# A change to a kernel

A Trainium2 kernel in raw Bass. Each change is traced through the code before it is run; then its result is given, and at the end why.

## The inputs

From the reference program:

~~~python
kernel_name = 'mk_audio_tower_d1_tok_audfeat1024_r4_31e672'
~~~

The reference program's inputs, by name, type and shape:

~~~text
x: float32 [32, 375, 80]
L0_tok_W1: float32 [640, 256]
L0_tok_b1: float32 [256]
L0_tok_W2: float32 [256, 256]
L0_tok_b2: float32 [256]
L0_tok_gamma: float32 [256]
L0_tok_beta: float32 [256]
L0_attn_kernel: float32 [3, 16, 256, 64]
L0_attn_WO: float32 [1, 1024, 256]
L0_ffn_shared_up: float32 [1, 256, 1024]
L0_ffn_shared_down: float32 [1, 1024, 256]
L0_ffn_routed_up: float32 [8, 256, 1024]
L0_ffn_routed_down: float32 [8, 1024, 256]
L0_ffn_router_w: float32 [256, 8]
~~~

## The kernel

This version passes the check below. Parts that the changes do not touch are left out, as marked.

~~~python
from contextlib import ExitStack
import concourse.bass as bass
from concourse import mybir
ALU = mybir.AluOpType
ACT = mybir.ActivationFunctionType
F32 = mybir.dt.float32
F32R = mybir.dt.float32r
I32 = mybir.dt.int32
U32 = mybir.dt.uint32
AX = mybir.AxisListType.X
P = 128
EPS = 1e-5
HI, LO = 0, 1
PASSES = ((HI, HI), (HI, LO), (LO, HI))
# ... lines 15 to 21 left out
def ge(eng, s, value):
    if not (isinstance(value, int) and value <= 0):
# ... lines 24 to 27 left out
def newton(eng, step, y, h, t, consts):
    unit, half3 = (c.broadcast_to([y.shape[0], y.shape[1]]) for c in consts)
    if step == 1:
        return eng.tensor_tensor(y, y, unit, ALU.mult)
    k = (step - 2) % 4
# ... lines 33 to 39 left out
def audio_tower_kernel(nc, x, W1, b1, W2, b2, gamma, beta, qkv_w, WO, sh_up, sh_down, rt_up, rt_down, router_w, out):
# ... lines 41 to 50 left out
    NG = B // GB
    N = GB * TP
# ... lines 53 to 56 left out
    F = sh_up.shape[2]
    FC = F // P
# ... lines 59 to 62 left out
    ln_out = nc.dram_tensor("ln_out", (NG, P, 2, MC * N), F32).ap()
# ... lines 64 to 70 left out
    with ExitStack() as ctx:
        def sb(c, name, shape, dt=F32):
            return c.enter_context(nc.sbuf_tensor(name, shape, dt))
# ... lines 74 to 78 left out
        wA = sb(ctx, "wA", [P, 2, 4096], F32R)
# ... lines 80 to 89 left out
        gcols = lambda g: bass.ds(g * N, N)
        with ExitStack() as c:
# ... lines 92 to 102 left out
            t1 = sb(c, "t1", [P, MC, N])
            t1s = sb(c, "t1s", [P, 2, MC, N], F32R)
# ... lines 105 to 201 left out
            def _(pe):
# ... lines 203 to 210 left out
                def layer1(g, m):
# ... lines 212 to 214 left out
                    for tap, (q, s) in enumerate(TAPS):
                        if g == 0 and m == 0:
                            pe.wait_ge(w_lo, tap + 1)
                        for wp, dp in PASSES:
                            ins = pe.matmul(l1_ps[:, m, 0:N], w1[:, wp, tap, m * P:(m + 1) * P],
# ... lines 220 to 222 left out
                def layer2(g):
# ... lines 224 to 226 left out
                    for m in range(MC):
                        ge(pe, l2_relu, (g - 1) * MC + (m + 1))
                        k = 0
                        for q in range(MC):
                            for wp, dp in PASSES:
                                ins = pe.matmul(l2_ps[:, m, 0:N], w2[:, wp, q, m * P:(m + 1) * P], t1s[:, dp, q, :],
# ... lines 233 to 251 left out
            def _(act):
                def turned_hi(g, b):
# ... lines 254 to 256 left out
                    act.activation(grp[g % 2][:, HI, :, b, 0:FG], tr_ps[:, b % 2, 0:3, 0:FG], ACT.Copy).then_inc(grp_hi, 1)
                def relu1(g, m):
                    ge(act, l1_split, (g - 1) * MC + (m + 1))
                    act.wait_ge(l1_done, g * MC + (m + 1))
                    act.activation(t1[:, m, :], l1_ps[:, m, 0:N], ACT.Relu, bias=b1c[:, m:m + 1]).then_inc(l1_relu, 1)
                def relu2(g, m):
                    act.wait_ge(l2_done, g * MC + (m + 1))
                    act.activation(hT[:, m, gcols(g)], l2_ps[:, m, 0:N], ACT.Relu, bias=b2c[:, m:m + 1]
                                   ).then_inc(l2_relu, 1)
                def attn_part(k):
                    act.wait_ge(attn_in[k % 4], 16 * (1 if k < 4 else 1 + ATTN_LOADS[k]))
                    w = (wA, wB)[k // 4]
                    act.activation(w[:, HI, quarter(k)], raw_w[:, quarter(k)], ACT.Copy).then_inc(attn_hi, 1)
# ... lines 270 to 275 left out
                for i, part in enumerate(W_PARTS):
                    act.wait_ge(w_in[i], 32 if i == 1 else 16)
                    for q in part:
                        to = w1[:, HI, q, :] if q < 5 else w2[:, HI, q - 5, :]
# ... lines 280 to 297 left out
            def _(dve):
                def turned_lo(g, b):
                    dve.wait_ge(grp_hi, g * GB + (b + 1))
                    dve.tensor_tensor(grp[g % 2][:, LO, :, b, 0:FG], tr_ps[:, b % 2, 0:3, 0:FG],
                                      grp[g % 2][:, HI, :, b, 0:FG], ALU.subtract).then_inc(grp_lo, 1)
                def split1(g, m):
                    ge(dve, l2_done, g * MC)
                    dve.wait_ge(l1_relu, g * MC + (m + 1))
                    dve.tensor_copy(t1s[:, HI, m, :], t1[:, m, :]).then_inc(l1_hi, 1)
                    dve.wait_ge(l1_hi, g * MC + (m + 1))
                    dve.tensor_tensor(t1s[:, LO, m, :], t1[:, m, :], t1s[:, HI, m, :], ALU.subtract
# ... lines 309 to 313 left out
                def attn_part(k):
                    dve.wait_ge(attn_hi, k + 1)
                    w = (wA, wB)[k // 4]
                    dve.tensor_tensor(w[:, LO, quarter(k)], raw_w[:, quarter(k)], w[:, HI, quarter(k)], ALU.subtract
# ... lines 318 to 321 left out
                for q in range(7):
                    dve.wait_ge(w_hi, q + 1)
                    to, hi_part = ((w1[:, i, q, :] if q < 5 else w2[:, i, q - 5, :]) for i in (LO, HI))
                    dve.tensor_tensor(to, raw_s[:, q, :], hi_part, ALU.subtract).then_inc(w_lo, 1)
# ... lines 326 to 351 left out
                for step in range(1, ROOT_STEPS):
                    chain.then(newton(dve, step, bn_scale[:, :], bn_t[:, 0, :], bn_t[:, 1, :], root_consts(P)))
# ... lines 354 to 356 left out
                chain.then(dve.tensor_tensor(bn_shift[:, :], bet[:, :], bn_shift[:, :], ALU.subtract))
        hs = [sb(ctx, "hs%d" % i, [P, MC, N]) for i in (1, 2)]
# ... lines 359 to 365 left out
        sx = sb(ctx, "sx", [P, 2, MC, N], F32R)
        split2 = sb(ctx, "split2", [P, 2, MC, N], F32R)
# ... lines 368 to 375 left out
        both = sb(ctx, "both", small)
# ... lines 377 to 414 left out
        with ExitStack() as c:
            NU = 2 * NJ
            VW = 2 * P
            xg = sb(c, "xg", [P, 2, MC, N], F32R)
            qT = sb(c, "qT", [P, 2, N])
            kT = sb(c, "kT", [P, 2, N])
# ... lines 421 to 463 left out
            def number(g, tile, back=0):
# ... lines 465 to 468 left out
                if not isinstance(g, int):
                    return (g - 1) * size["middle"] + (before + series["middle"].index(tile) + 1 - back * size["middle"])
                g -= back
                if g < 0:
                    return series["start"].index(tile) + 1
                if g == 0:
                    return size["start"] + series["first"].index(tile) + 1
                if g < NG - 1:
                    return before + (g - 1) * size["middle"] + series["middle"].index(tile) + 1
                before += (NG - 2) * size["middle"]
                if g == NG - 1:
                    return before + series["last"].index(tile) + 1
                return before + size["last"] + series["drain"].index(tile) + 1
# ... lines 482 to 498 left out
            def logits_tile(pe, g, n):
                pe.wait_ge(ln[1]["lo"], n * MC + MC)
                begin(pe, g, "logits")
                for b in range(GB):
                    for m in range(MC):
                        to = pj_ps[0:TP, 1, b * 2 * E:(b + 1) * 2 * E]
                        pe.matmul(to, split2[:, HI, m, b * TP:(b + 1) * TP], rw_s[:, m, :, :].rearrange("p s e -> p (s e)"),
                                  start=(m == 0), stop=False)
                        ins = pe.matmul(to[:, 0:E], split2[:, LO, m, b * TP:(b + 1) * TP], rw_s[:, m, HI, :],
                                        start=False, stop=(m == 1))
                ins.then_inc(filled[1], 1)
            def rank_tile(pe, g, n):
# ... lines 511 to 513 left out
                pe.matmul(to[:, 0:GB * E], before_w[:, :], both[0:SL, :, :].rearrange("p b e -> p (b e)"),
                          start=True, stop=False)
                for k in range(1, GB):
                    pe.matmul(to[:, k * E:GB * E], ones_w[:, :],
                              both[0:SL, 0:GB - k, :].rearrange("p b e -> p (b e)"), start=False, stop=(k == GB - 1))
                for b in range(GB):
                    ins = pe.matmul(to[:, GB * E:(GB + 1) * E], ones_w[:, :], both[0:SL, b, :],
                                    start=(b == 0), stop=(b == GB - 1))
                ins.then_inc(filled[1], 1)
            def take_rows(act, g, i, r, n, x):
                act.wait_ge(filled[0], number(g, "p%d%d" % (i + 1, r)))
                if r == 0 and not (isinstance(n, int) and n == 0):
# ... lines 526 to 528 left out
            def hi(act, g, i, m, n):
                act.wait_ge(filled[m], number(g, "z%d%d" % (i + 1, m)))
                if i == 0:
                    for b in range(2):
                        if m == 0 and not (isinstance(g, int) and g < 0):
                            act.wait_ge(filled[b], number(g, "v3%d" % (2 + b)))
                elif m == 0 and not (isinstance(n, int) and n == 0):
# ... lines 536 to 538 left out
                act.activation(to[:, HI, m, :], pj_ps[:, m, 0:N], ACT.Copy).then_inc(ln[i]["hi"], 1)
# ... lines 540 to 562 left out
            def root(eng, i, n):
                for step in range(1, ROOT_STEPS):
                    eng.wait_ge(ln[i]["chain"], n * LN_STEPS + 3 + step)
                    newton(eng, step, row_r[i][:, :], row_h[i][:, :], row_t[i][:, :], root_consts(TP)).then_inc(ln[i]["chain"], 1)
            def normalise(dve, g, i, n, x, to):
                dve.wait_ge(ln[i]["chain"], n * LN_STEPS + LN_STEPS)
                if to is x_rows and not (isinstance(n, int) and n == 0):
# ... lines 570 to 572 left out
                for b in range(GB):
                    ins = dve.tensor_scalar(to[:, b, :], x[:, b, :], row_mv[i][:, b, 0:1], row_r[i][:, b:b + 1],
                                            ALU.subtract, ALU.mult)
                ins.then_inc(ln[i]["out"], 1)
            def lo(dve, i, m, n):
                dve.wait_ge(ln[i]["hi"], n * MC + (m + 1))
                to, z = (xg, split2)[i], pj_ps[:, m, 0:N]
                dve.tensor_tensor(to[:, LO, m, :], z, to[:, HI, m, :], ALU.subtract
                                  ).then_inc(*((taken[m], 1) if i == 0 else (ln[1]["lo"], 1)))
            def keep(dve, m, n):
                dve.tensor_tensor(hT[:, m, gcols(n)], hs[1][:, m, :], pj_ps[:, m, 0:N], ALU.add).then_inc(taken[m], 1)
            R_STEPS = 11
            R_AFTER = {"max": 1, "shift": 2, "recip": 3, "scale": 4, "top": 5, "index": 6, "expert": 7, "masks": 8,
                       "both": 9, "pick": 10, "slots": 11}
            wide = lambda a: a.unsqueeze(2).broadcast_to(small)
            def route(dve, n, step, at=None):
                done = lambda ins: ins.then_inc(r_chain, 1)
                if step in R_AFTER:
                    dve.wait_ge(r_chain, n * R_STEPS + R_AFTER[step])
                if step == "copy":
                    done(dve.tensor_reduce(ex[:, :, :], at, AX, ALU.add))
                elif step == "max":
                    done(dve.tensor_reduce(row_mx[:, :], ex[:, :, :], AX, ALU.max))
                elif step == "shift":
                    dve.tensor_tensor(ex[:, :, :], ex[:, :, :], wide(row_mx[:, :]), ALU.subtract
                                      ).then_inc(logits_shifted, 1)
                elif step == "sum":
                    dve.wait_ge(logits_exp, n + 1)
                    done(dve.tensor_reduce(row_sum[:, :], ex[:, :, :], AX, ALU.add))
                elif step == "recip":
                    done(dve.reciprocal(row_sum[:, :], row_sum[:, :]))
                elif step == "scale":
                    done(dve.tensor_tensor(ex[:, :, :], ex[:, :, :], wide(row_sum[:, :]), ALU.mult))
                elif step == "top":
# ... lines 607 to 610 left out
                elif step == "index":
# ... lines 612 to 615 left out
                elif step == "expert":
                    done(dve.tensor_copy(idx[:, :, :], top_i[:, :, 0:2]))
                elif step == "masks":
# ... lines 619 to 622 left out
                elif step == "both":
                    dve.tensor_tensor(both[:, :, :], mask[:, 0, :, :], mask[:, 1, :, :], ALU.add).then_inc(masks_done, 1)
                elif step == "rank":
                    ranks = at[:, 0:GB * E].rearrange("p (b e) -> p b e", e=E)
                    done(dve.tensor_tensor(rank[:, :, :], ranks, next_row[:, :].unsqueeze(1).broadcast_to(small), ALU.add))
                elif step == "pick":
# ... lines 629 to 631 left out
                elif step == "slots":
# ... lines 633 to 637 left out
            def take_ranks(dve, g, n):
                dve.wait_ge(filled[1], number(g, "rank"))
                route(dve, n, "rank", pj_ps[0:TP, 1, 0:(GB + 1) * E])
# ... lines 641 to 643 left out
            def take_logits(dve, g, n):
                dve.wait_ge(filled[1], number(g, "logits"))
                route(dve, n, "copy", pj_ps[0:TP, 1, 0:GB * 2 * E].rearrange("p (b s e) -> p b e s", b=GB, s=2))
# ... lines 647 to 674 left out
            def _(sp):
# ... lines 676 to 679 left out
                sp.dma_start(raw2[:, 2048:4096].rearrange("p (c n) -> p c n", c=FC),
# ... lines 681 to 690 left out
            def _(pe):
# ... lines 692 to 702 left out
                def qk_tile(g, tile):
# ... lines 704 to 706 left out
                    for m in range(MC):
                        for wp, dp in PASSES:
                            at = m * 2048 + t * 1024 + j * P
                            ins = pe.matmul(pj_ps[:, t, 0:N], wA[:, wp, at:at + P], xg[:, dp, m, :],
# ... lines 711 to 743 left out
                def output(g, j, ms=range(MC)):
# ... lines 745 to 747 left out
                    for m in ms:
                        for k, (wp, dp) in enumerate(PASSES):
                            at = 2048 + j * HD + m * P
                            ins = pe.matmul(y_ps[:, m, 0:N], wB[:, wp, at:at + P],
# ... lines 752 to 824 left out
            def _(act):
                def take(g, tile):
                    act.wait_ge(filled[0], number(g, tile))
                def take_q(g, j, n):
                    take(g, "q%d" % j)
                    ge(act, scores_done, n * NJ + (j - 1))
                    act.activation(qT[:, j % 2, :], pj_ps[:, 0, 0:N], ACT.Copy).then_inc(taken[0], 1)
# ... lines 832 to 836 left out
                def normalise_batch(n):
                    if not (isinstance(n, int) and n == 0):
                        act.wait_ge(filled[0], number(n - 1, "p11", back=1))
                    for m in range(MC):
                        ins = act.activation(hs[0][:, m, :], hT[:, m, gcols(n)], ACT.Identity,
                                             bias=bn_shift[:, m:m + 1], scale=bn_scale[:, m:m + 1])
                    ins.then_inc(affine, 1)
                def affine_in_place(n):
                    act.wait_ge(affine, n + 1)
                    for m in range(MC):
                        ins = act.activation(hT[:, m, gcols(n)], hT[:, m, gcols(n)], ACT.Identity,
                                             bias=bn_shift[:, m:m + 1], scale=bn_scale[:, m:m + 1])
                    ins.then_inc(in_place, 1)
                def exps(g, u):
                    act.wait_ge(shifted, g * NU + (u + 1))
                    act.activation(prob[:, u % 4, :, 0:SL], prob[:, u % 4, :, 0:SL], ACT.Exp, scale=SCALE
# ... lines 853 to 857 left out
                def take_o(g, j):
                    act.wait_ge(pv_done, g * NJ + (j + 1))
                    ge(act, wo_done, g * NJ + (j - 1))
                    act.activation(oT[:, j % 2, HI, :, :].rearrange("p b t -> p (b t)"), o_ps[:, 0:N], ACT.Copy
# ... lines 862 to 904 left out
                def shared_hi(q):
# ... lines 906 to 908 left out
                    act.activation(wA[:, HI, cols], raw2[:, cols], ACT.Copy).then_inc(sh_hi, 1)
# ... lines 910 to 925 left out
            def _(dve):
                def take(g, tile):
                    dve.wait_ge(filled[1], number(g, tile))
                def take_k(g, j, n):
                    take(g, "k%d" % j)
                    ge(dve, scores_done, n * NJ + (j - 1))
                    dve.tensor_copy(kT[:, j % 2, :], pj_ps[:, 1, 0:N]).then_inc(taken[1], 1)
# ... lines 933 to 937 left out
                def add(n):
                    dve.wait_ge(wo_done, n * NJ + NJ)
                    dve.wait_ge(in_place, n + 1)
                    if not (isinstance(n, int) and n == 0):
                        dve.wait_ge(taken[1], number(n, "z21"))
                    for m in range(MC):
                        ins = dve.tensor_tensor(hs[1][:, m, :], hT[:, m, gcols(n)], y_ps[:, m, 0:N], ALU.add)
                    ins.then_inc(h_added, 1)
                def shift(g, u):
# ... lines 947 to 951 left out
                    dve.tensor_tensor(prob[:, u % 4, :, 0:SL], s4, mx[:, u % 2, :].unsqueeze(2).broadcast_to([TP, 4, SL]),
                                      ALU.subtract).then_inc(shifted, 1)
# ... lines 954 to 959 left out
                def take_o(g, j):
                    dve.wait_ge(o_hi, g * NJ + (j + 1))
                    dve.tensor_tensor(oT[:, j % 2, LO, :, :].rearrange("p b t -> p (b t)"), o_ps[:, 0:N],
                                      oT[:, j % 2, HI, :, :].rearrange("p b t -> p (b t)"), ALU.subtract
                                      ).then_inc(o_lo, 1)
                def routing(s, place, n):
                    plan = {12: ("max", "shift", ""), 13: ("sum", "recip", "scale top"), 14: ("", "", "index expert"),
                            15: ("", "masks both", "pick slots")}
                    for step in plan.get(s, ("", "", ""))[place].split():
                        route(dve, n, step)
# ... lines 970 to 1023 left out
                def shared_lo(q):
                    dve.wait_ge(sh_hi, q + 1)
                    cols = slice(q * 1024, (q + 1) * 1024)
                    dve.tensor_tensor(wA[:, LO, cols], raw2[:, cols], wA[:, HI, cols], ALU.subtract)
# ... lines 1028 to 1042 left out
                    g = NG - 1
                    total(g, NU - 1)
                    take_o(g, NJ - 2)
                    shared_lo(2)
                    shared_lo(3)
                    take_o(g, NJ - 1)
                    add(g)
                run(dve, start, group, drain)
            @block.gpsimd
            def _(pool):
                def group(g, behind, ahead, scattering=True):
                    for u in range(NU):
                        pool.wait_ge(recip_done, g * NU + (u + 1))
                        p = prob[:, u % 4, :, 0:SL]
                        pool.tensor_tensor(p, p, rc[:, u % 2, :].unsqueeze(2).broadcast_to([TP, 4, SL]), ALU.mult
                                           ).then_inc(scaled, 1)
                        if u == 4 and ahead:
                            root(pool, 0, g + 1)
                        if u == 6 and behind:
                            root(pool, 1, g - 1)
                        if scattering and u < GB:
                            scatter(pool, g - 2, 2 * u, x_rows)
                            scatter(pool, g - 2, 2 * u + 1, x_rows)
                def start():
                    pool.memset(prob[:, :, :, :], 0.0).then_inc(ring_zero, 1)
                    pool.memset(zeros[:, :], 0.0).then_inc(ring_zero, 1)
                    pool.memset(before_w[:, :], 1.0).then_inc(ones_set, 1)
                    pool.memset(ones_w[:, :], 1.0).then_inc(tri_set, 1)
                    pool.wait_ge(ones_set, 1)
                    pool.affine_select(out=before_w[:, :], in_=before_w[:, :], compare_op=ALU.is_gt, fill=0.0, base=0,
                                       pattern=[[1, TP]], channel_multiplier=-1).then_inc(tri_set, 1)
                    pool.wait_ge(rw_in, 16)
                    pool.tensor_tensor(rw_s[:, :, HI, :], rw[:, :, :], zero_c[:, 0:1].unsqueeze(2).broadcast_to([P, MC, E]),
                                       ALU.add).then_inc(rw_hi, 1)
                    pool.wait_ge(rw_hi, 1)
                    pool.tensor_tensor(rw_s[:, :, LO, :], rw[:, :, :], rw_s[:, :, HI, :], ALU.subtract).then_inc(rw_lo, 1)
                start()
                group(0, False, True, False)
                group(1, True, True, False)
                with pool.Fori(2, NG - 1) as g:
                    group(g, True, True)
                group(NG - 1, True, False)
        raw_sh.close()
        with ExitStack() as c:
            G1 = 3
            YR = 8
            raw = sb(c, "raw", [P, 4096])
            limits = sb(c, "limits", [1, MAXT - 1])
            over = sb(c, "over", [1, E, MAXT - 1])
# ... lines 1092 to 1098 stand in the diff
            rows_out = sb(c, "rows_out", [P, 2, HD])
            fin = sb(c, "fin", [P, 2 * QG, HD])
            meta_t = sb(c, "meta_t", [P, SL])
            meta_in = sb(c, "meta_in", [4 * NQ, QR])
            p_q = sb(c, "p_q", [P, 2, NQ])
            slot_q = sb(c, "slot_q", [P, 2, NQ], U32)
            up_ps = ps(c, "up_ps", [P, 4, 512])
            dn_ps = ps(c, "dn_ps", [P, MC, 512])
            tr_ps = pj_ps
            act_ps = (dn_ps[:, 1, 0:ET], tr_ps[:, 1, 0:ET])
            tiles_set = sem(c, "tiles_set")
            v_chain = sem(c, "t_chain")
            up_done = sem(c, "up_done")
            gelu_done = sem(c, "gelu_done")
            act_hi = sem(c, "act_hi")
            act_lo = sem(c, "act_lo")
            dn_done = sem(c, "dn_done")
            summed = sem(c, "summed")
            bt_done = sem(c, "bt_done")
            bt_out = sem(c, "bt_out")
            base_stored = sem(c, "base_stored")
            w0_in = sem(c, "w0_in")
            w0_hi = sem(c, "w0_hi")
            w0_lo = sem(c, "w0_lo")
            w_in = sem(c, "w_in")
            w_hi = sem(c, "w_hi")
            w_split = sem(c, "w_split")
            rows_loaded = sem(c, "rows_loaded")
            xt_done = sem(c, "rxt_done")
            x_hi = sem(c, "rx_hi")
            x_lo = sem(c, "rx_lo")
            rup_done = sem(c, "rup_done")
            rgelu_done = sem(c, "rgelu_done")
            ract_lo = sem(c, "ract_lo")
            rdn_done = sem(c, "rdn_done")
            y_out = sem(c, "y_out")
            y_stored = sem(c, "y_stored")
            rows_ready = sem(c, "rows_ready")
            packed = sem(c, "packed")
            meta_turned = sem(c, "meta_turned")
            meta_out = sem(c, "meta_out")
            meta_stored = sem(c, "meta_stored")
            meta_loaded = sem(c, "meta_loaded")
            meta_back = sem(c, "meta_back")
            meta_set = sem(c, "meta_set")
            weighed = sem(c, "weighed")
            summed_y = sem(c, "summed_y")
            closed = sem(c, "closed")
            gathered = [sem(c, "gathered_%d" % b) for b in range(YR)]
# ... lines 1148 to 1152 left out
            weights = (wB, wA)
            LN, LG = NG - 1, NG
# ... lines 1155 to 1160 left out
            def first_row(e, t):
                return nc.s_assert_within(e * CAP + t * ET, 0, E * CAP - ET,
                                          skip_runtime_bounds_check_because="an expert's tiles are among its slots")
# ... lines 1164 to 1167 left out
            def _(pool):
                for s in (rgelu_done, y_out, ract_lo, y_stored, rdn_done, xt_done):
                    pool.sem_inc(s, 1)
                for i in range(2 * GB):
                    scatter(pool, LN - 1, i, x_rows)
                for i in range(2 * GB):
                    scatter(pool, LN, i, rows[1])
                def fetch(n, par, up, down):
                    w = weights[par]
                    pool.dma_start(raw[:, 0:2048].rearrange("p (c n) -> p c n", c=MC), up).then_inc(w_in, 16)
                    pool.dma_start(raw[:, 2048:4096].rearrange("p (c n) -> p c n", c=FC), down).then_inc(w_in, 16)
                    pool.wait_ge(w_in, n * 32)
                    if isinstance(n, int) and n == 1:
                        pool.wait_ge(dn_done, G1)
                    else:
                        pool.wait_ge(rdn_done, 1 + tiles_before(pool, n - 1))
                    for q in range(4):
                        cols = slice(q * 1024, (q + 1) * 1024)
                        pool.tensor_tensor(w[:, HI, cols], raw[:, cols], zero_c[:, 0:1].broadcast_to([P, 1024]), ALU.add
                                           ).then_inc(w_hi, 1)
                        pool.wait_ge(w_hi, (n - 1) * 4 + (q + 1))
                        ins = pool.tensor_tensor(w[:, LO, cols], raw[:, cols], w[:, HI, cols], ALU.subtract)
# ... lines 1190 to 1216 left out
            def _(sp):
# ... lines 1218 to 1238 left out
                def store_last(r):
                    sp.wait_ge(closed, 2 + r)
                    to = out[LN * GB + 2 * r:LN * GB + 2 * r + 2].rearrange("b s n -> s b n")
# ... lines 1242 to 1245 left out
                sp.dma_start(raw[:, 2048:4096].rearrange("p (c n) -> p c n", c=FC),
                             rt_down[0].rearrange("(c p) n -> p c n", p=P)).then_inc(w0_in, 16)
                sp.wait_ge(up_done, FC)
                load_split(sp, 1)
                store_split(sp, LN)
                for g in range(2, G1 + 1):
                    sp.wait_ge(up_done, g * FC)
# ... lines 1253 to 1261 left out
                sp.wait_ge(tiles_set, 1)
                sp.wait_ge(scattered, 2 * B * 16)
                with sp.Fori(0, E) as e:
                    n, t0 = tiles_of(sp, e)
                    with sp.Fori(0, n) as t:
                        sp.wait_ge(xt_done, 1 + t0 + t)
                        sp.dma_start(rows_in[:, :, :], slots[bass.ds(first_row(e, t), ET), :].rearrange("(p a) n -> p a n", a=2)
                                     ).then_inc(rows_loaded, 16)
                n, t0 = tiles_of(sp, E - 1)
                sp.wait_ge(xt_done, 1 + t0 + n)
                sp.wait_ge(y_stored, 1 + 16)
                sp.dma_start(rows_in[:, :, :], slots[0:ET, :].rearrange("(p a) n -> p a n", a=2)).then_inc(rows_loaded, 16)
                store(G1 - 1)
                load_base(0)
                load_base(1)
                store_out(0)
                load_base(2)
                store(G1)
                store_out(1)
                load_base(3)
                store(G1 + 1)
                store_out(2)
                load_base(4)
                store_out(3)
                store(G1 + 2)
                load_base(5)
                store_out(4)
                store(G1 + 3)
                load_base(6)
                store_out(5)
                store_out(6)
                store_last(0)
                store_last(1)
                sp.wait_ge(out_done[0], NG // 2 * 32)
                sp.wait_ge(out_done[1], (NG // 2 + 1) * 32)
            @block.tensor
            def _(pe):
                def turn(g):
                    pe.wait_ge(summed, g + 1)
                    ge(pe, bt_out, g * 2)
                    for r in range(2):
                        for q in range(2):
                            for m in range(MC):
                                b = 2 * r + q
                                ins = pe.transpose(tr_ps[0:TP, r, q * HD + m * P:q * HD + (m + 1) * P],
                                                   bg[:, m, b * TP:(b + 1) * TP], ident[:, :])
                        ins.then_inc(bt_done, 1)
                def up(w, g, fs=range(FC)):
                    if fs[0] == 0:
# ... lines 1311 to 1317 stand in the diff
                                at = m * F + f * P
                                ins = pe.matmul(up_ps[:, f % 4, 0:N], w[:, wp, at:at + P], sx[:, dp, m, :],
                                                start=(k == 0), stop=(k == 5))
                                k += 1
                        ins.then_inc(up_done, 1)
                def down(w, g, fs=range(FC)):
                    if fs[0] == 0 and not (isinstance(g, int) and g == 0):
                        pe.wait_ge(summed, g)
                    for f in fs:
                        pe.wait_ge(act_lo, g * FC + (f + 1))
                        for m in range(MC):
                            for k, (wp, dp) in enumerate(PASSES):
                                at = 2048 + f * HD + m * P
                                ins = pe.matmul(dn_ps[:, m, 0:N], w[:, wp, at:at + P], act_s[:, dp, f, :],
                                                start=(f == 0 and k == 0), stop=(f == FC - 1 and k == 2))
                    if fs[-1] == FC - 1:
                        ins.then_inc(dn_done, 1)
                def turn_rows(n0):
                    pe.wait_ge(rows_loaded, n0 * 16 + 16)
                    for m in range(MC):
                        for a in range(2):
                            ins = pe.transpose(tr_ps[:, 0, (2 * m + a) * P:(2 * m + a + 1) * P],
                                               rows_in[:, a, m * P:(m + 1) * P], ident[:, :])
                    ins.then_inc(xt_done, 1)
                def tile(w, e, n0):
                    pe.wait_ge(w_split, e + 1)
                    pe.wait_ge(x_lo, n0 + 1)
                    for f in range(FC):
                        pe.wait_ge(rgelu_done, 1 + n0 * FC + max(f - 3, 0))
                        k = 0
                        for m in range(MC):
                            for wp, dp in PASSES:
                                at = m * F + f * P
                                ins = pe.matmul(up_ps[:, f % 4, 0:ET], w[:, wp, at:at + P], rx[:, dp, m, :],
                                                start=(k == 0), stop=(k == 5))
                                k += 1
                        ins.then_inc(rup_done, 1)
                    pe.wait_ge(bt_out, G1 * 2)
                    turn_rows(n0 + 1)
                    pe.wait_ge(y_out, 1 + n0)
                    for a in range(2):
                        k = 0
                        for f in range(FC):
                            if a == 0:
                                pe.wait_ge(ract_lo, 1 + n0 * FC + (f + 1))
                            for dp, wp in PASSES:
                                at = 2048 + f * HD
                                ins = pe.matmul(dn_ps[:, 0, a * HD:(a + 1) * HD], act_s[:, dp, f, a * P:(a + 1) * P],
                                                w[:, wp, at:at + HD], start=(k == 0), stop=(k == 3 * FC - 1))
                                k += 1
                    ins.then_inc(rdn_done, 1)
# ... lines 1369 to 1380 stand in the diff
                up(wA, 1)
                pe.wait_ge(taken[0], number(LG, "z20"))
                pe.wait_ge(taken[1], number(LG, "rank"))
                pe.wait_ge(packed, 1)
                pe.transpose(tr_ps[:, 0, 0:SL], pack[0:SL, :, :, :].rearrange("p a k b -> p (a k b)"), ident[0:SL, 0:SL]
                             ).then_inc(meta_turned, 1)
                down(wA, 1, range(0, 1))
                pe.wait_ge(meta_out, 1)
                turn(0)
                down(wA, 1, range(1, FC))
                up(wA, 2)
                turn(1)
                down(wA, 2, range(0, 3))
                pe.wait_ge(bt_out, 2 * 2)
                pe.wait_ge(meta_loaded, 16)
                pe.transpose(tr_ps[0:QR, 0, 0:4 * NQ], meta_in[:, :], ident[0:4 * NQ, 0:4 * NQ]).then_inc(meta_back, 1)
                down(wA, 2, range(3, 6))
                pe.wait_ge(meta_set, 1)
                turn_rows(0)
                down(wA, 2, range(6, FC))
                pe.wait_ge(x_lo, 1)
                turn(G1 - 1)
                pe.wait_ge(tiles_set, 1)
                with pe.Fori(0, E // 2) as i:
                    for par in range(2):
                        e = i * 2 + par
                        n, t0 = tiles_of(pe, e)
                        with pe.Fori(0, n) as t:
                            tile(weights[par], e, t0 + t)
                pe.wait_ge(w_split, E + 1)
                n, t0 = tiles_of(pe, E - 1)
                pe.wait_ge(x_lo, t0 + n + 1)
                pe.wait_ge(y_out, 1 + t0 + n)
                up(wB, G1)
                down(wB, G1)
                with pe.Fori(G1 + 1, NG) as g:
                    up(wB, g)
                    turn(g - 1)
                    down(wB, g)
                turn(NG - 1)
            @block.scalar
            def _(act):
# ... lines 1423 to 1431 stand in the diff
                        act.wait_ge(bt_done, g * 2 + (r + 1))
                        act.activation(b_rows[:, 2 * r:2 * r + 2, :].rearrange("p b n -> p (b n)"), tr_ps[0:TP, r, :], ACT.Copy
                                       ).then_inc(bt_out, 1)
                def take_x(n0):
                    act.wait_ge(xt_done, 1 + n0 + 1)
                    act.activation(rx[:, HI, :, :].rearrange("p m t -> p (m t)"), tr_ps[:, 0, :], ACT.Copy).then_inc(x_hi, 1)
                def w0_part(q):
                    cols = slice(q * 1024, (q + 1) * 1024)
                    act.activation(wB[:, HI, cols], raw[:, cols], ACT.Copy).then_inc(w0_hi, 1)
                take_rows(act, LG, 1, 0, LN, rows[1])
                take_rows(act, LG, 1, 1, LN, rows[1])
                gelus(0, range(0, 2))
                hi(act, LG, 1, 0, LN)
                hi(act, LG, 1, 1, LN)
                gelus(0, range(2, 4))
                exp_logits(act, LN)
                gelus(0, range(4, FC))
                gelus(1)
                act.wait_ge(meta_turned, 1)
                act.activation(meta_t[:, :], tr_ps[:, 0, 0:SL], ACT.Copy).then_inc(meta_out, 1)
                take_rows_out(0)
                act.wait_ge(w0_in, 32)
                w0_part(0)
                w0_part(1)
                gelus(2, range(0, 4))
                w0_part(2)
                gelus(2, range(4, FC))
                w0_part(3)
                take_rows_out(1)
                take_x(0)
                take_rows_out(2)
                act.wait_ge(bt_out, G1 * 2)
                act.wait_ge(summed, G1)
                act.wait_ge(tiles_set, 1)
                with act.Fori(0, E) as e:
                    n, t0 = tiles_of(act, e)
                    with act.Fori(0, n) as t:
                        n0 = t0 + t
                        for f in range(FC):
                            act.wait_ge(rup_done, n0 * FC + (f + 1))
                            act.wait_ge(ract_lo, 1 + n0 * FC + max(f - 1, 0))
                            act.activation(act_ps[f % 2], up_ps[:, f % 4, 0:ET], ACT.Gelu)
                            if f == 0:
                                act.wait_ge(rdn_done, 1 + n0)
                            act.activation(act_s[:, HI, f, 0:ET], up_ps[:, f % 4, 0:ET], ACT.Gelu).then_inc(rgelu_done, 1)
                        take_x(n0 + 1)
                        act.wait_ge(rdn_done, 1 + n0 + 1)
                        act.wait_ge(y_stored, 1 + n0 * 16)
                        act.activation(rows_out[:, :, :].rearrange("p a n -> p (a n)"), dn_ps[:, 0, :], ACT.Copy
                                       ).then_inc(y_out, 1)
                        act.wait_ge(y_out, 1 + n0 + 1)
                        act.dma_start(slots[bass.ds(first_row(e, t), ET), :].rearrange("(p a) n -> p a n", a=2),
                                      rows_out[:, :, :]).then_inc(y_stored, 16)
                gelus(G1)
                load_split(act, G1 + 1)
                with act.Fori(G1 + 1, NG - 1) as g:
                    gelus(g)
                    load_split(act, g + 1)
                    take_rows_out(g - 1)
                gelus(NG - 1)
                take_rows_out(NG - 2)
            @block.vector
# ... lines 1494 to 1502 stand in the diff
                    ge(dve, bt_done, g * 2)
                    for m in range(MC):
                        ins = dve.tensor_tensor(bg[:, m, :], hT[:, m, gcols(g)], dn_ps[:, m, 0:N], ALU.add)
                    ins.then_inc(summed, 1)
                def combine(b):
                    g, f = divmod(b, QG)
                    if f == 0:
                        dve.wait_ge(base_in[g % 2], g // 2 * 32 + 32)
                    acc = fin[0:QR, g % 2 * QG + f, :]
                    dve.wait_ge(gathered[b % YR], b // YR * 32 + 32)
                    for k, done in ((0, first), (1, combined)):
                        dve.scalar_tensor_tensor(out=acc, in0=y_ring(b, k), scalar=p_q[0:QR, k, b:b + 1], in1=acc,
                                                 op0=ALU.mult, op1=ALU.add).then_inc(done, 1)
                        if k == 0:
                            dve.wait_ge(first, b + 1)
                def weigh(b):
                    p = lambda k: (p_q[0:QR, k, b:b + 1] if b < QL else
                                   pack[0:SL, 1, k, LN * GB + b - QL:LN * GB + b - QL + 1])
                    dve.wait_ge(gathered[b % YR], b // YR * 32 + 32)
                    dve.tensor_scalar(y_ring(b, 0), y_ring(b, 0), p(0), None, ALU.mult).then_inc(weighed, 1)
                    dve.wait_ge(weighed, b - QS + 1)
                    dve.scalar_tensor_tensor(out=y_ring(b, 0), in0=y_ring(b, 1), scalar=p(1), in1=y_ring(b, 0),
                                             op0=ALU.mult, op1=ALU.add).then_inc(summed_y, 1)
                def close_chunks():
                    g = LN - 1
                    dve.wait_ge(base_in[g % 2], g // 2 * 32 + 32)
                    dve.wait_ge(summed_y, QG)
                    for b in range(QS, QL):
                        acc = fin[0:QR, g % 2 * QG + b - QS, :]
                        ins = dve.tensor_tensor(acc, acc, y_ring(b, 0), ALU.add)
                    ins.then_inc(closed, 1)
                def close_clips(r):
                    dve.wait_ge(bt_done, LN * 2 + r + 1)
                    dve.wait_ge(summed_y, QG + 2 * r + 2)
                    dve.wait_ge(base_stored, LN * 32)
                    for q in range(2):
                        ins = dve.tensor_tensor(b_rows[0:SL, 2 * r + q, :], tr_ps[0:SL, r, q * HD:(q + 1) * HD],
                                                y_ring(QL + 2 * r + q, 0), ALU.add)
                    ins.then_inc(closed, 1)
                def take_meta():
                    dve.wait_ge(meta_back, 1)
                    every = tr_ps[0:QR, 0, 0:4 * NQ].rearrange("p (a k q) -> p a k q", a=2, k=2)
                    dve.tensor_copy(slot_q[0:QR, :, :], every[:, 0])
                    dve.tensor_copy(p_q[0:QR, :, :], every[:, 1]).then_inc(meta_set, 1)
                def take_x(n0):
                    dve.wait_ge(x_hi, n0 + 1)
                    dve.tensor_tensor(rx[:, LO, :, :].rearrange("p m t -> p (m t)"), tr_ps[:, 0, :],
                                      rx[:, HI, :, :].rearrange("p m t -> p (m t)"), ALU.subtract).then_inc(x_lo, 1)
                def w0_part(q):
                    cols = slice(q * 1024, (q + 1) * 1024)
                    dve.wait_ge(w0_hi, q + 1)
                    dve.tensor_tensor(wB[:, LO, cols], raw[:, cols], wB[:, HI, cols], ALU.subtract).then_inc(w0_lo, 1)
                def splits(g, fs=range(FC)):
                    for f in fs:
                        split(g, f)
                def count_tiles():
                    ch = Chain(dve, v_chain)
                    for k in range(MAXT - 1):
                        dve.memset(limits[:, k:k + 1], float(ET * (k + 1)))
                    for e in range(E):
                        ins = dve.tensor_scalar(tiles_f[:, 0, e:e + 1], next_row[0:1, e:e + 1], float(-e * CAP), None, ALU.add)
                    ch.then(ins)
                    wide = [1, E, MAXT - 1]
                    ch.then(dve.tensor_tensor(over[:, :, :], tiles_f[:, 0, :].unsqueeze(2).broadcast_to(wide),
                                              limits[:, :].unsqueeze(1).broadcast_to(wide), ALU.is_gt))
                    ch.then(dve.tensor_reduce(tiles_f[:, 0, :], over[:, :, :], AX, ALU.add))
                    ch.then(dve.tensor_scalar(tiles_f[:, 0, :], tiles_f[:, 0, :], 1.0, None, ALU.add))
                    ch.then(dve.memset(tiles_f[:, 1, :], 0.0))
                    for e in range(1, E):
                        ch.then(dve.tensor_tensor(tiles_f[:, 1, e:e + 1], tiles_f[:, 1, e - 1:e], tiles_f[:, 0, e - 1:e],
                                                  ALU.add))
                    dve.tensor_copy(tiles_i[:, :, :], tiles_f[:, :, :]).then_inc(tiles_set, 1)
                moments(dve, LG, 1, LN, rows[1])
                spread(dve, 1, LN)
                root(dve, 1, LN)
                normalise(dve, LG, 1, LN, rows[1], rows[1])
                splits(0, range(0, 1))
                lo(dve, 1, 0, LN)
                lo(dve, 1, 1, LN)
                splits(0, range(1, 2))
                keep(dve, 0, LN)
                keep(dve, 1, LN)
                take_logits(dve, LG, LN)
# ... lines 1586 to 1594 stand in the diff
                splits(0, range(5, FC))
                add(0)
                dve.wait_ge(slots_set, NG)
                dve.sem_inc(packed, 1)
                splits(1)
                count_tiles()
                add(1)
                w0_part(0)
                w0_part(1)
                splits(2, range(0, 4))
                w0_part(2)
                splits(2, range(4, FC))
                take_meta()
                take_x(0)
                add(2)
                w0_part(3)
                dve.wait_ge(tiles_set, 1)
                with dve.Fori(0, E) as e:
                    n, t0 = tiles_of(dve, e)
                    with dve.Fori(0, n) as t:
                        n0 = t0 + t
                        for f in range(FC):
                            dve.wait_ge(rgelu_done, 1 + n0 * FC + (f + 1))
                            dve.tensor_tensor(act_s[:, LO, f, 0:ET], act_ps[f % 2], act_s[:, HI, f, 0:ET],
                                              ALU.subtract).then_inc(ract_lo, 1)
                        take_x(n0 + 1)
                n, t0 = tiles_of(dve, E - 1)
                dve.wait_ge(rdn_done, 1 + t0 + n)
                splits(G1)
                add(G1)
                chunks = {G1 + 1: range(0, 6), G1 + 2: range(6, 12), G1 + 3: range(12, 15), G1 + 4: range(15, QS)}
                for g in range(G1 + 1, NG):
                    for f in range(FC):
                        split(g, f)
                        for b in chunks[g][f - 3:f - 2] if f >= 3 else ():
                            combine(b)
                    for b in chunks[g][FC - 3:]:
                        combine(b)
                    if g == LN:
                        for b in range(QS, QL + GB - 1):
                            weigh(b)
                        close_chunks()
                    add(g)
                weigh(QL + GB - 1)
                close_clips(0)
                close_clips(1)
_INS = ["x", "L0_tok_W1", "L0_tok_b1", "L0_tok_W2", "L0_tok_b2", "L0_tok_gamma", "L0_tok_beta", "L0_attn_kernel",
        "L0_attn_WO", "L0_ffn_shared_up", "L0_ffn_shared_down", "L0_ffn_routed_up", "L0_ffn_routed_down",
        "L0_ffn_router_w"]
# ... lines 1644 to 1658 left out
~~~

## The check

Each version is built for the chip and then run in the instruction-level simulator with its race detector on. The run must end, and the outputs must be finite and agree with the reference within bounds. A version can fail by a data race, a semaphore race, a deadlock, NaN or inf, wrong values, a read of memory that it has not written, or a refusal by the build. The simulator fills memory that was never written with NaN and refuses most reads of bytes that still belong to an earlier tile.

## Change 1, to the kernel above

~~~diff
--- before.py
+++ after.py
@@ -1092,7 +1092,6 @@
             tiles_f = sb(c, "tiles_f", [1, 2, E])
             rows_in = sb(c, "rows_in", [P, 2, HD])
             rx = sb(c, "rx", [P, 2, MC, ET], F32R)
-            act_f = sb(c, "act_f", [P, 2, N])
             act_s = sb(c, "act_s", [P, 2, FC, N], F32R)
             bg = sb(c, "bg", [P, MC, N])
             b_rows = sb(c, "b_rows", [TP, GB, HD])
@@ -1311,7 +1310,7 @@
                         pe.wait_ge(sx_in, (g + 1) * 16)
                     for f in fs:
                         if f >= 4 or not (isinstance(g, int) and g == 0):
-                            pe.wait_ge(gelu_done, g * FC + (f - 3))
+                            pe.wait_ge(act_lo, g * FC + (f - 3))
                         k = 0
                         for m in range(MC):
                             for wp, dp in PASSES:
@@ -1369,12 +1368,12 @@
                 rows_tile(pe, LG, 1, 0, LN)
                 up(wA, 0, range(0, 1))
                 rows_tile(pe, LG, 1, 1, LN)
-                up(wA, 0, range(1, 6))
+                up(wA, 0, range(1, 4))
                 back_tile(pe, LG, 1, 0, LN, rows[1])
                 back_tile(pe, LG, 1, 1, LN, rows[1])
-                up(wA, 0, range(6, 7))
+                up(wA, 0, range(4, 6))
                 logits_tile(pe, LG, LN)
-                up(wA, 0, range(7, FC))
+                up(wA, 0, range(6, FC))
                 down(wA, 0, range(0, 3))
                 rank_tile(pe, LG, LN)
                 down(wA, 0, range(3, FC))
@@ -1423,9 +1422,11 @@
                 def gelus(g, fs=range(FC)):
                     for f in fs:
                         act.wait_ge(up_done, g * FC + (f + 1))
-                        if f >= 2 or not (isinstance(g, int) and g == 0):
-                            act.wait_ge(act_lo, g * FC + (f - 1))
-                        act.activation(act_f[:, f % 2, :], up_ps[:, f % 4, 0:N], ACT.Gelu).then_inc(gelu_done, 1)
+                        if f == 0 and not (isinstance(g, int) and g == 0):
+                            act.wait_ge(dn_done, g)
+                        act.activation(act_s[:, HI, f, :], up_ps[:, f % 4, 0:N], ACT.Gelu).then_inc(act_hi, 1)
+                        act.wait_ge(act_hi, g * FC + (f + 1))
+                        act.activation(up_ps[:, f % 4, 0:N], up_ps[:, f % 4, 0:N], ACT.Gelu).then_inc(gelu_done, 1)
                 def take_rows_out(g):
                     ge(act, base_stored, g * 32)
                     for r in range(2):
@@ -1494,9 +1495,7 @@
             def _(dve):
                 def split(g, f):
                     dve.wait_ge(gelu_done, g * FC + (f + 1))
-                    dve.tensor_copy(act_s[:, HI, f, :], act_f[:, f % 2, :]).then_inc(act_hi, 1)
-                    dve.wait_ge(act_hi, g * FC + (f + 1))
-                    dve.tensor_tensor(act_s[:, LO, f, :], act_f[:, f % 2, :], act_s[:, HI, f, :], ALU.subtract
+                    dve.tensor_tensor(act_s[:, LO, f, :], up_ps[:, f % 4, 0:N], act_s[:, HI, f, :], ALU.subtract
                                       ).then_inc(act_lo, 1)
                 def add(g):
                     dve.wait_ge(dn_done, g + 1)
@@ -1586,9 +1585,12 @@
                 route(dve, LN, "max")
                 route(dve, LN, "shift")
                 splits(0, range(2, 3))
-                for step in ("sum", "recip", "scale", "top", "index", "expert", "masks", "both"):
+                for step in ("sum", "recip", "scale", "top"):
                     route(dve, LN, step)
-                splits(0, range(3, 5))
+                splits(0, range(3, 4))
+                for step in ("index", "expert", "masks", "both"):
+                    route(dve, LN, step)
+                splits(0, range(4, 5))
                 take_ranks(dve, LG, LN)
                 route(dve, LN, "pick")
                 route(dve, LN, "slots")
~~~

### Trace

1. The hunks, in diff order.
 - Allocation: `act_f` [P, 2, N] is removed, freeing SBUF.
 - `up`: the reuse wait on `up_ps` changes from `gelu_done` to `act_lo`, same value g*FC+(f-3).
 - PE prologue: `up(wA, 0)` is cut as 0, 1–3, 4–5, 6–7 around the back tiles and logits.
 - `gelus`: Gelu goes to `act_s` HI (`act_hi`), then in place on `up_ps` (`gelu_done`). The old `act_lo` wait goes, and `dn_done >= g` comes at f == 0.
 - `split`: the copy and its `act_hi` wait go. The subtract reads `up_ps` and `act_s` HI, and increments `act_lo`.
 - DVE prologue: split 3 moves between `top` and `index`, and split 4 stays before `take_ranks`.

2. Sizes. `raw2[:, 2048:4096]` is viewed with c=FC, and `down` indexes `2048 + f * HD + m * P` with m in 0..1, so HD=256 and FC=8. `up_ps` is [P, 4, 512] fp32, so each f % 4 owns one 2 KiB bank.

3. Are the operands legal? ScalarE reads `up_ps` and writes it as fp32; the Trainium skill's PSUM page allows ScalarE 4-byte PSUM writes. The HI output is `act_s` in F32R, which the routed loop also writes from a Gelu. The subtract has one PSUM input (`up_ps`) and one SBUF input (`act_s` HI), within the one-PSUM-input limit for VectorE. LO is Gelu in fp32 minus its rounded HI, the value formerly formed from `act_f`. Both Gelus take the same source, because the first leaves `up_ps` intact.

4. Can the in-place Gelu overwrite `up_ps` while the first Gelu still reads it? The line `act.wait_ge(act_hi, g * FC + (f + 1))` stands between them. For g=0, f=0 it needs 1; for g=2, f=3 it needs 20; for g=NG-1, f=7 it needs NG*8. Each f increments once, so the first Gelu is complete. ACT is now the only printed writer of `act_hi`.

5. Does DVE read both operands after their writes? `split` waits `gelu_done >= g*8+f+1`. That increment belongs to the in-place Gelu, issued after the `act_hi` wait. HI and the PSUM value are therefore both complete. `down` waits `act_lo >= g*8+f+1`, which covers HI through the same chain and LO directly.

6. Could PE overwrite a bank still used by ACT or DVE? For g=0, f=4 uses bank 0 and waits `act_lo >= 1`, i.e. split 0 has read it; f=7 waits 4. For g=1, f=0 waits 5, i.e. split(0,4), the last user of bank 0. For g=1, f=3 waits 8. The change to `act_lo` is exactly what the later DVE read requires, and ACT's write precedes it. At any moment PE, ACT and DVE sit in different banks, or are ordered within one.

7. The removed wait `act_lo >= g*FC+(f-1)` protected the two `act_f` slots, which no longer exist. The new hazard is `act_s` HI of group g against `down` of g-1. At f=0, g=1 ACT waits `dn_done >= 1`; at g=3 it waits 3; in the Fori g is a register, so `isinstance` is false and the wait is emitted. Later f follow on the same engine after that wait. Partial calls for g=2 start with `range(0, 4)`, which contains 0. LO writes follow through `gelu_done`.

8. The routed boundary. The first routed tile writes `up_ps` when `rgelu_done` is only preset to 1. PE already issued `down(wA, 2, ...)`, whose waits reach `act_lo >= 24`, so all DVE reads of `up_ps` are over. ACT passes `summed >= G1` before routed HI writes, so `down` 2 has finished. Afterwards ACT has waited for each tile's `rdn_done`, and PE waits `y_out` before `up(wB, G1)`. DVE's routed reads are of `act_ps`, not `up_ps`.

9. Does the prologue deadlock? PE: rows 0, f0, rows 1, f1–3, back tiles, f4–5, logits, f6–7, down 0–2, rank, down 3–7. ACT: `take_rows` twice, gelus 0–1, `hi` twice, gelus 2–3, `exp_logits`, gelus 4–7.
 - Back tiles need `normalise`, which DVE issues before split 0.
 - f4 needs split 0, which needs gelu 0: free.
 - f5 needs split 1, behind `lo` 0 and 1, which need `hi`, which needs the back tiles already issued.
 - Logits needs `lo` and, presumably in `begin`, earlier reads; the body of `begin` is left out.
 - f6 needs `act_lo` 3: split 2 follows `take_logits` and `shift`. Logits precedes f6 on PE. Here the old cut, with f6 ahead of logits, would have blocked; the new cut removes that cycle.
 - f7 needs 4: split 3 follows `sum` to `top`, which need `exp_logits`; ACT reaches it after gelus 2–3, whose matmuls are issued.
 - Rank needs `both`, after split 3; split 3 needs only gelu 3.
 - Split 4 needs gelu 4, after `exp_logits`; f4 is long issued. Rank itself waits for `both`, presumably through `masks_done`, before split 4.
 - Splits 5–7 follow `take_ranks`; rank precedes down 3–7 on PE. The order is acyclic.

10. Group 1: `up(wA, 1)` f4 needs `act_lo` 9. DVE reaches split(1,0) after `add(0)`, needing `dn_done` 1, and `slots_set`; `down` 0 precedes `up` 1 on PE. `packed` comes before `splits(1)` on DVE, so PE's later wait is met.

11. Group 2: ACT's new `dn_done >= 2` needs `down(wA, 1)`, whose splits(1) are done by DVE. PE needs `meta_out` and turn(0), both served by ACT before gelus(2). DVE's `w0_part(0)` and `(1)` need ACT parts issued before gelus(2, 0–3). f7 needs 20, i.e. split(2,3), before `w0_part(2)`; ACT issues that part after gelu 3. Later `meta_back`, `meta_set` and `take_x` follow unchanged order.

12. Tail: f7 of group g needs split(g,3), which DVE issues before the first `combine` of that group. ACT's `dn_done >= g` at f0 is no later than DVE's `add(g-1)`, already required before splits(g). PE's `turn(g-2)`, ahead of `down(g-1)`, needs `bt_out` from `take_rows_out(g-3)`, which ACT issued two gelus earlier. No cycle forms.

13. The routing steps keep their order and their `r_chain` counts; a split between `top` and `index` touches none of their tensors. Any use of `act_f` or `gelu_done` in left-out lines cannot be checked.

14. Weighing: no printed fault remains. The riskiest access is the in-place Gelu on `up_ps` with DVE reading it, closed by `pe.wait_ge(act_lo, g * FC + (f - 3))` and the `act_hi` wait. The tighter prologue is the second risk, closed by the moved cuts. The forecast is that the version will pass.

Verdict before the run: it passes the check (chance of passing: 91 in 100).

### Result

The version passed the check. It also gave the right result on a Trainium2 chip.

## Why change 1 passed

A near version deadlocked:

~~~text
DeadlockException: Deadlock detected!
simulate(): machine quiescent with 23 timeline(s) still parked — deadlock:
  core 0 I-6699: parked on SemWait { wait: SyncWait { sync_type: semaphore, id: 153, ant_name: Some("slots_set"), wait_mode: sem_ge_imm, wait_value: Some(8), wait_reg: None }, receive_overhead_ns: 8 }
  core 0 I-7088: parked on SemWait { wait: SyncWait { sync_type: semaphore, id: 182, ant_name: Some("up_done"), wait_mode: sem_ge_imm, wait_value: Some(8), wait_reg: None }, receive_overhead_ns: 0 }
[cut]
~~~

From that version to this one:

~~~diff
--- before.py
+++ after.py
@@ -1369,10 +1369,10 @@
                 up(wA, 0, range(0, 1))
                 rows_tile(pe, LG, 1, 1, LN)
-                up(wA, 0, range(1, 6))
+                up(wA, 0, range(1, 4))
                 back_tile(pe, LG, 1, 0, LN, rows[1])
                 back_tile(pe, LG, 1, 1, LN, rows[1])
-                up(wA, 0, range(6, 7))
+                up(wA, 0, range(4, 6))
                 logits_tile(pe, LG, LN)
-                up(wA, 0, range(7, FC))
+                up(wA, 0, range(6, FC))
                 down(wA, 0, range(0, 3))
                 rank_tile(pe, LG, LN)
@@ -1586,7 +1586,10 @@
                 route(dve, LN, "shift")
                 splits(0, range(2, 3))
-                for step in ("sum", "recip", "scale", "top", "index", "expert", "masks", "both"):
+                for step in ("sum", "recip", "scale", "top"):
                     route(dve, LN, step)
-                splits(0, range(3, 5))
+                splits(0, range(3, 4))
+                for step in ("index", "expert", "masks", "both"):
+                    route(dve, LN, step)
+                splits(0, range(4, 5))
                 take_ranks(dve, LG, LN)
                 route(dve, LN, "pick")
~~~

The in-place Gelu makes DVE read `up_ps`, so `up` must wait for `act_lo` before PE reuses a bank. That wait, `pe.wait_ge(act_lo, g * FC + (f - 3))`, is where the change could most easily break. On in-order queues, PE may issue matmul f only when nothing needed for split f-4 sits behind it on PE. The rule comes from the code.

In the near version PE issued `up(wA, 0, range(1, 6))` before the back tiles. At f=5 it needs `act_lo` 2, which is split 1. DVE issues split 1 after `lo(dve, 1, 0, LN)` and `lo(dve, 1, 1, LN)`. Those need ACT's `hi`, which needs the back tiles, which stand behind f=5 on PE. The same cut put f=6, needing `act_lo` 3 (split 2, after `take_logits`), ahead of `logits_tile`, which would close a second cycle.

The printed part of the message shows two waits, likely these downstream ones: `up_done` 8 is SP's `sp.wait_ge(up_done, FC)`, and `slots_set` 8 is a wait for the last group's slots. The PE wait itself is not printed; it is likely in the cut part.

Moving f=4 and f=5 behind the back tiles and f=6 behind the logits removes both cycles. Before change 1, `up` waited on `gelu_done`: f=5 needed only gelus 0 and 1, which ACT issues before `hi`.

The trace in hindsight. The forecast was right. Step 9 decided it: it closes f5 with "the back tiles already issued" and names the old cut's cycle at f6. The f5 cycle is met first in the near version; the trace names only f6 as blocking there, but does close f5 for this version. One clause is false: step 11 says that ACT serves `turn(0)`, but `turn(0)` runs on PE and waits for `summed` 1 from DVE's `add(0)`, and its `bt_out` wait asks only for 0. `add(0)` stands before `splits(1)` on DVE and needs only `down` 0, so the step's conclusion holds. The waits recount: for g=1, 5 at f=0, 8 at f=3 and 9 at f=4; for g=2, 20 at f=7; `act_lo` 24 after group 2. Step 9 leaned on left-out lines for the body of `begin` and for the wait at the head of `rank_tile`; the simulator pass settles the deadlock doubt there, and the chip run gave the right result.

To carry over. When a buffer-reuse wait moves to a later consumer's semaphore, walk each in-order queue and check that the producer's next fill does not stand ahead of other work which that consumer's engine must finish first.
